# Moving the s1-row store from the SP queue to the ACT queue in the fused graph-attention and layernorm kernel

A Trainium2 kernel in raw Bass, reviewed for correctness before it was run.

## The reference

~~~python
import numpy as np
import jax
import jax.numpy as jnp
def _softmax(x, axis=-1):
    return jax.nn.softmax(x, axis=axis)
def _gelu(x):
    return jax.nn.gelu(x, approximate=True)
def _silu(x):
    return jax.nn.silu(x)
def _sigmoid(x):
    return jax.nn.sigmoid(x)
def _layernorm(x, axis=-1, eps=1e-5):
    m = jnp.mean(x, axis=axis, keepdims=True)
    v = jnp.var(x, axis=axis, keepdims=True)
    return (x - m) / jnp.sqrt(v + eps)
def _scatter_add(tgt, idx, src, axis=0):
    return tgt.at[idx].add(src)
def _segment_sum(src, seg, n):
    return jax.ops.segment_sum(src, seg, n)
kernel_name = 'mk_adj_resnorm_d1_adj_256_fcae62'
def setup_inputs(seed: int = 0):
    np.random.seed(seed)
    _w = jnp.asarray
    def _rec_inputs():
        import jax
        import jax.numpy as jnp
        _gk = jax.random.key(seed)
        x = -0.0002928 + 1 * jax.random.normal(jax.random.fold_in(_gk, 1), (8, 2048, 256), jnp.float32)
        _a = jax.random.bernoulli(jax.random.fold_in(_gk, 2), 0.015625, (8, 2048, 2048))
        _a = jnp.logical_or(_a, jnp.swapaxes(_a, -1, -2))
        _a = jnp.logical_or(_a, jnp.eye(2048, dtype=bool))
        adj = _a.astype(jnp.int32)
        return x, adj
    x, adj = _rec_inputs()
    def _L0_gnn_setup():
        import jax, jax.numpy as jnp
        import numpy as np
        ALPHA = 0.2
        NEG_INF = -9000000000000000.0
        key = jax.random.key(seed)
        k1, k2, k3, k4 = jax.random.split(key, 4)
        B, N, D = (8, 2048, 256)
        h = jax.random.normal(k1, (B, N, D), dtype=jnp.float32)
        adj = jax.random.randint(k2, (B, N, N), 0, 2, dtype=jnp.int32)
        W = jax.random.normal(k3, (D, D), dtype=jnp.float32) * (1.0 / np.sqrt(D))
        a = jax.random.normal(k4, (2 * D, 1), dtype=jnp.float32) * 0.05
        return {'h': h, 'adj': adj, 'W': W, 'a': a}
    _L0_gnn_all = _L0_gnn_setup()
    _L0_gnn_in = {k: v for k, v in _L0_gnn_all.items() if k in ('W', 'a', )}
    del _L0_gnn_all
    return {
        "x": x,
        "adj": adj,
        "L0_gnn_W": _L0_gnn_in["W"],
        "L0_gnn_a": _L0_gnn_in["a"],
    }
def reference(x, adj, L0_gnn_W, L0_gnn_a):
    import jax
    import jax.numpy as jnp
    def _L0_gnn_ref(h, adj, W, a):
        import jax, jax.numpy as jnp
        import numpy as np
        ALPHA = 0.2
        NEG_INF = -9000000000000000.0
        Wh = jnp.einsum('bnd,od->bno', h, W)
        D = Wh.shape[-1]
        a1, a2 = (a[:D, 0], a[D:, 0])
        s1 = Wh @ a1
        s2 = Wh @ a2
        e = jax.nn.leaky_relu(s1[:, :, None] + s2[:, None, :], negative_slope=ALPHA)
        e = jnp.where(adj > 0, e, NEG_INF)
        attention = jax.nn.softmax(e, axis=-1)
        h_prime = jnp.einsum('bij,bjd->bid', attention, Wh)
        return h_prime
    x = _layernorm(x + _L0_gnn_ref(x, adj, L0_gnn_W, L0_gnn_a), axis=-1)
    return x
_drawn_inputs = setup_inputs
def setup_inputs(seed=0):
    import zlib
    import numpy as np
    out = dict(_drawn_inputs(seed))
    spreads = {}
    factors = {}
    for name, (base, spread) in spreads.items():
        noise = np.random.default_rng([zlib.crc32(name.encode()), seed]).standard_normal(out[name].shape)
        drawn = base * np.exp(spread * noise) if base else spread * noise
        out[name] = jnp.asarray(drawn.astype(out[name].dtype))
    for name, factor in factors.items():
        out[name] = (out[name] * factor).astype(out[name].dtype)
    return out
~~~

## The kernel before

This version passed the check below.

~~~python
from contextlib import ExitStack
import concourse.bass as bass
from concourse import mybir
P = 128
ALPHA = 0.2
NEG_INF = -9.0e15
LN_EPS = 1e-5
S2_BOUND = 5.0
VAR_MIN, VAR_MAX = 1e-3, 256.0
LOG_SCALE = 2.772588722239781
ALU = mybir.AluOpType
ACT = mybir.ActivationFunctionType
F32 = mybir.dt.float32
F16 = mybir.dt.float16
F8 = mybir.dt.float8e4
I32 = mybir.dt.int32
U32 = mybir.dt.uint32
U8 = mybir.dt.uint8
AX_X = mybir.AxisListType.X
EDGE = 0x40
EDGE_WORD = 0x40404040
S2, S2A, S1, S1P, S1N, NS2 = range(6)
NE = 6
C_S1, C_NS2, C_CI, C_AI = range(4)
NC_ = 4
class Count:
    def __init__(self):
        self.base, self.n = 0, 0
    def round(self, base):
        self.base, self.n = base, 0
    def add(self, k=1):
        self.n += k
        return self.base + self.n
def gat_kernel(nc, x, adj, W, a, out):
    B, N, D = x.shape
    KB = D // P
    NT = N // P
    R = 4
    GR = R * P
    GN = N // GR
    TQ = 4
    QC = TQ * P
    DV = D + 1
    DE = D + NE
    STEPS = B * NT
    GROUPS = B * GN
    assert GN == 4 and NT == 4 * TQ and GR == 512
    xf = x.rearrange("b n d -> (b n) d")
    adjf = adj.rearrange("b n m -> (b n) m")
    outf = out.rearrange("b n d -> (b n) d")
    s1_dram = nc.dram_tensor("s1_rows", [GROUPS, GR], F32, kind="Internal").ap()
    with ExitStack() as ctx:
        def sb(name, shape, dt=F32):
            return ctx.enter_context(nc.sbuf_tensor(name, shape, dt))
        def psum(name, shape, dt=F32):
            return ctx.enter_context(nc.psum_tensor(name, shape, dt))
        def sem(name):
            return ctx.enter_context(nc.semaphore(name))
        ident = sb("ident", [P, P])
        w_sb = sb("w_sb", [P, KB, D])
        a_sb = sb("a_sb", [P, 2, KB])
        wt = sb("wt", [P, KB, DE])
        v = sb("v", [P, 2, NT, 4, D + 2], F16)
        adj_q = sb("adj_q", [P, TQ, R, QC], I32)
        mask = sb("mask", [P, N], U32)
        m1 = sb("m1", [P, 2, NT, P], U32)
        m2 = sb("m2", [P, 2, NT, P], U32)
        zb = sb("zb", [P, 2, TQ, GR], U8)
        s1r = sb("s1r", [P, 2, GR])
        xg = sb("xg", [P, 2, R, D])
        xr = sb("xr", [P, 2, R, D])
        xT = sb("xT", [P, 2, KB, P])
        yb = sb("yb", [P, 2, R, D])
        ub = sb("ub", [P, 2, DV])
        tb = sb("tb", [P, 2, DV])
        sct = sb("sct", [P, 2, 8])
        bd = sb("bd", [P, 2, 2])
        dh = sb("dh", [P, 2, 2], F16)
        scores = sb("scores", [P, STEPS, NC_])
        acg = sb("acg", [P, 2, R, 2])
        nsq = sb("nsq", [P, 2, TQ])
        rd = sb("rd", [P, 2])
        st = sb("st", [P, 2, 6])
        mv = sb("mv", [P, 2, 2])
        ve = sb("ve", [P, 2])
        rs = sb("rs", [P, 2])
        nm = sb("nm", [P, 2])
        nb = sb("nb", [P, 2])
        consts = sb("consts", [P, 4])
        ok = sb("ok", [P, 4])
        spare = sb("spare", [P, 4])
        ps_t = [psum(f"ps_t{i}", [P, 512]) for i in range(2)]
        acc1 = [psum(f"acc1_{i}", [P, 512]) for i in range(2)]
        acc2 = [psum(f"acc2_{i}", [P, 512]) for i in range(2)]
        ps_x = psum("ps_x", [P, 512])
        ps_w = psum("ps_w", [P, 512])
        w_in = sem("w_in")
        ident_zero = sem("ident_zero")
        ident_ok = sem("ident_ok")
        wt_ps = sem("wt_ps")
        wt_ok = sem("wt_ok")
        consts_ok = sem("consts_ok")
        adj_in = [sem(f"adj_in{i}") for i in range(TQ)]
        x_in = [sem(f"x_in{i}") for i in range(2)]
        xr_in = [sem(f"xr_in{i}") for i in range(2)]
        s1_out = sem("s1_out")
        s1_in = [sem(f"s1_in{i}") for i in range(2)]
        stored = [sem(f"stored{i}") for i in range(2)]
        mask_ok = sem("mask_ok")
        maskT_ps = sem("maskT_ps")
        m_ok = sem("m_ok")
        xT_ps = sem("xT_ps")
        xT_ok = sem("xT_ok")
        wh_ps = sem("wh_ps")
        ext_ok = sem("ext_ok")
        hi_ok = sem("hi_ok")
        lo_ok = sem("lo_ok")
        acc_ps = sem("acc_ps")
        acg_ok = sem("acg_ok")
        t_ok = sem("t_ok")
        u_ok = sem("u_ok")
        bn_ok = sem("bn_ok")
        rs_ok = sem("rs_ok")
        o_ok = sem("o_ok")
        act_chain = sem("act_chain")
        dve_chain = sem("dve_chain")
        pool_chain = sem("pool_chain")
        T0, U0, A0, B0 = 2, 2, 1, 1
        block = ctx.enter_context(nc.Block())
        class At:
            def __init__(self, b, gp, gpar, c, par):
                self.b, self.gp, self.gpar, self.c, self.par = b, gp, gpar, c, par
                self.G = b * GN + gp * 2 + gpar
                self.s = self.G * 4 + c
                last = isinstance(b, int) and isinstance(gp, int)
                G = self.G if last else 0
                self.main = not (last and self.G < 0)
                self.proj = not last or G + 4 < GROUPS
                self.xpose = not last or self.s + 17 < STEPS
                self.split = not last or -1 <= G < GROUPS - 1
                self.mask = not last or -2 <= G < GROUPS - 2
        def wait(eng, s, value):
            if not isinstance(value, int) or value > 0:
                eng.wait_ge(s, value)
        def run(eng, group):
            for g in range(GN):
                group(-1, g // 2, g % 2, 1)
            with eng.Fori(0, (B - 2) // 2) as pair:
                for par in range(2):
                    with eng.Fori(0, 2) as gp:
                        for gpar in range(2):
                            group(pair * 2 + par, gp, gpar, par)
            with eng.Fori(0, 2) as gp:
                for gpar in range(2):
                    group(B - 2, gp, gpar, 0)
            for g in range(GN):
                group(B - 1, g // 2, g % 2, 1)
        @block.sync
        def _(sp):
            sp.dma_start(w_sb[:], W.rearrange("(c p) k -> p c k", p=P)).then_inc(w_in, 16)
            with nc.allow_non_contiguous_dma("512 words once"):
                sp.dma_start(a_sb[:], a.rearrange("(h c p) one -> p h (c one)", h=2, p=P)).then_inc(w_in, 16)
            def known(*values):
                for value in values:
                    if not isinstance(value, int):
                        sp.compute_val(value)
            def x_rows(X):
                return xf[bass.ds(X * GR, GR), :].rearrange("(c p) d -> p c d", p=P)
            sp.dma_start(xg[:, 0], x_rows(0)).then_inc(x_in[0], 16)
            def group(b, gp, gpar, par):
                G = b * GN + gp * 2 + gpar
                static = isinstance(G, int)
                if not static or G + 5 <= GROUPS:
                    src = x_rows(min(G + 5, GROUPS - 1) if static else G + 5)
                    known(G * 4 + 16, src.offset * 4)
                    wait(sp, xT_ps, G * 4 + 16)
                    sp.dma_start(xg[:, (gpar + 1) % 2], src).then_inc(x_in[(gpar + 1) % 2], 16)
                if not static or -3 <= G < GROUPS - 3:
                    src = scores[:, bass.ds(G * 4 + 12, 4), C_S1]
                    dst = s1_dram[bass.ds(G + 3, 1), :].rearrange("o (c p) -> p (o c)", p=P)
                    known(src.offset * 4, dst.offset * 4)
                    wait(sp, lo_ok, G * 4 + 16)
                    with nc.allow_non_contiguous_dma("512 words"):
                        sp.dma_start(dst, src).then_inc(s1_out, 16)
                for c in range(4):
                    if not static or -3 <= G < GROUPS - 3:
                        src = adjf[bass.ds((G + 3) * GR, GR), c * QC:(c + 1) * QC].rearrange("(p r) j -> p r j", r=R)
                        known(src.offset * 4, G * 4 + 8 + c + 1)
                        wait(sp, mask_ok, G * 4 + 8 + c + 1)
                        sp.dma_start(adj_q[:, c], src).then_inc(adj_in[c], 16)
                    if c == 1 and (not static or -1 <= G < GROUPS - 1):
                        src = x_rows(G + 1)
                        known(src.offset * 4, G * 4 + B0)
                        wait(sp, bn_ok, G * 4 + B0)
                        sp.dma_start(xr[:, (gpar + 1) % 2], src).then_inc(xr_in[(gpar + 1) % 2], 16)
                    if c == 1 and (not static or -2 <= G < GROUPS - 2):
                        src = s1_dram[bass.ds(G + 2, 1), :].broadcast_to([P, GR])
                        known(src.offset * 4, (G + 3) * 16, G * 4 + 4)
                        wait(sp, s1_out, (G + 3) * 16)
                        wait(sp, m_ok, G * 4 + 4)
                        sp.dma_start(s1r[:, gpar], src).then_inc(s1_in[gpar], 16)
            for g in range(GN):
                group(-1, g // 2, g % 2, 1)
            with sp.Fori(0, (B - 2) // 2) as pair:
                for par in range(2):
                    with sp.Fori(0, 2) as gp:
                        for gpar in range(2):
                            group(pair * 2 + par, gp, gpar, par)
            for g in range(2 * GN):
                group(B - 2 + g // GN, g % GN // 2, g % 2, g // GN)
        @block.gpsimd
        def _(pool):
            nc.gpsimd.memset(ident[:], 0.0).then_inc(ident_zero, 1)
            pool.wait_ge(ident_zero, 1)
            nc.gpsimd.affine_select(out=ident[:], in_=ident[:], compare_op=ALU.not_equal, fill=1.0, base=0,
                                    pattern=[[-1, P]], channel_multiplier=1).then_inc(ident_ok, 1)
            pool.wait_ge(consts_ok, 4)
            K = 3
            def group(b, gp, gpar, par):
                for c in range(4):
                    at = At(b, gp, gpar, c, par)
                    if not at.main:
                        continue
                    i, s = c % 2, at.s
                    wait(pool, bn_ok, s + 1 + B0)
                    nc.gpsimd.tensor_tensor(ve[:, i:i + 1], mv[:, i, 1:2], consts[:, 0:1], ALU.add).then_inc(pool_chain, 1)
                    wait(pool, pool_chain, s * K + 1)
                    nc.gpsimd.tensor_tensor(rs[:, i:i + 1], ve[:, i:i + 1], consts[:, 1:2], ALU.pow).then_inc(pool_chain, 1)
                    wait(pool, pool_chain, s * K + 2)
                    nc.gpsimd.tensor_tensor(nm[:, i:i + 1], mv[:, i, 0:1], rs[:, i:i + 1], ALU.mult).then_inc(pool_chain, 1)
                    wait(pool, pool_chain, s * K + 3)
                    nc.gpsimd.tensor_tensor(nb[:, i:i + 1], consts[:, 2:3], nm[:, i:i + 1], ALU.subtract).then_inc(rs_ok, 1)
            run(pool, group)
        @block.tensor
        def _(pe):
            pe.wait_ge(ident_ok, 1)
            pe.wait_ge(w_in, 32)
            for kb in range(KB):
                for ob in range(KB):
                    mm = pe.transpose(ps_x[:, kb * D + ob * P:kb * D + (ob + 1) * P],
                                      w_sb[:, ob, kb * P:(kb + 1) * P], ident[:])
            mm.then_inc(acc_ps, A0)
            for kb in range(KB):
                for ob in range(KB):
                    mm = pe.matmul(ps_w[:, 2 * kb:2 * kb + 2], w_sb[:, ob, kb * P:(kb + 1) * P],
                                   a_sb[:, :, ob], start=(ob == 0), stop=(ob == KB - 1))
            mm.then_inc(wt_ps, 1)
            pe.wait_ge(wt_ok, 1)
            def x_tile(u):
                for kb in range(KB):
                    mm = pe.transpose(ps_x[:, kb * P:(kb + 1) * P], xg[:, u // 4, u % 4, kb * P:(kb + 1) * P], ident[:])
                mm.then_inc(xT_ps, 1)
            pe.wait_ge(x_in[0], 16)
            x_tile(0)
            def group(b, gp, gpar, par):
                for c in range(4):
                    at = At(b, gp, gpar, c, par)
                    s, G, n, m = at.s, at.G, at.s + 16, at.s + 4
                    if at.split:
                        wait(pe, mask_ok, m + 1)
                        wait(pe, m_ok, m - 1)
                        for i in range(TQ):
                            t = c * TQ + i
                            mm = pe.transpose(ps_t[c % 2][:, i * P:(i + 1) * P],
                                              mask[:].bitcast(F32)[:, t * P:(t + 1) * P], ident[:])
                        mm.then_inc(maskT_ps, 1)
                    if at.xpose or at.proj:
                        wait(pe, xT_ok, n + 1)
                    if at.xpose:
                        if c == 3:
                            wait(pe, x_in[(gpar + 1) % 2], 32 * at.b + 16 * at.gp + 16 * ((gpar + 5) // 2) + 16)
                        x_tile((gpar * 4 + c + 1) % 8)
                    if at.main:
                        if c == 0:
                            wait(pe, m_ok, G * 4 + 4)
                        if c == 0 and not at.proj:
                            wait(pe, lo_ok, at.b * NT + NT)
                        wait(pe, t_ok, s - 1 + T0)
                        wait(pe, u_ok, s - 1 + U0)
                    if at.proj:
                        wait(pe, lo_ok, n)
                        for kb in range(KB):
                            mm = pe.matmul(ps_w[:, 0:DE], xT[:, c % 2, kb, :], wt[:, kb, :],
                                           start=(kb == 0), stop=(kb == KB - 1))
                        mm.then_inc(wh_ps, 1)
                    if at.main:
                        for t in range(NT):
                            for acc, mk, kind in ((acc1, m1, 0), (acc2, m2, 2)):
                                for lo in range(2):
                                    mm = pe.matmul(acc[c % 2][:, 0:DV],
                                                   mk[:, gpar].bitcast(F8)[:, t, c * P:(c + 1) * P],
                                                   v[:, par, t, kind + lo, 0:DV],
                                                   start=(t == 0 and lo == 0), stop=(t == NT - 1 and lo == 1))
                        mm.then_inc(acc_ps, 1)
            run(pe, group)
        @block.scalar
        def _(act):
            act.wait_ge(consts_ok, 4)
            act.wait_ge(wt_ps, 1)
            nc.scalar.activation(wt[:, :, 0:D], ps_x[:, 0:KB * D].rearrange("p (k o) -> p k o", k=KB), ACT.Copy)
            sc12 = ps_w[:, 0:2 * KB].rearrange("p (k o) -> p k o", k=KB)
            for col, h, f in ((S2, 1, 1.0), (S2A, 1, ALPHA), (S1, 0, 1.0), (S1P, 0, 1 - ALPHA),
                              (S1N, 0, ALPHA - 1), (NS2, 1, -1.0)):
                last = nc.scalar.activation(wt[:, :, D + col:D + col + 1], sc12[:, :, h:h + 1], ACT.Copy, scale=f)
            last.then_inc(wt_ok, 1)
            nc.scalar.activation(spare[:, 0:1], consts[:, 0:1], ACT.Copy).then_inc(t_ok, T0)
            act.wait_ge(xT_ps, 1)
            nc.scalar.activation(xT[:, 0], ps_x[:, 0:KB * P].rearrange("p (k o) -> p k o", k=KB), ACT.Copy)\
              .then_inc(xT_ok, 1)
            K = 2
            def normalise(at, c):
                i = c % 2
                wait(act, rs_ok, at.G * 4 + c + 1)
                nc.scalar.activation(yb[:, at.gpar, c], yb[:, at.gpar, c], ACT.Identity,
                                     bias=nb[:, i:i + 1], scale=rs[:, i:i + 1]).then_inc(o_ok, 1)
            def group(b, gp, gpar, par):
                for c in range(4):
                    at = At(b, gp, gpar, c, par)
                    s, n, i = at.s, at.s + 16, c % 2
                    t = at.gp * 8 + gpar * 4 + c
                    if at.xpose:
                        wait(act, xT_ps, n + 2)
                        wait(act, wh_ps, n)
                        nc.scalar.activation(xT[:, 1 - i], ps_x[:, 0:KB * P].rearrange("p (k o) -> p k o", k=KB),
                                             ACT.Copy).then_inc(xT_ok, 1)
                    if at.proj:
                        wait(act, wh_ps, n + 1)
                        wait(act, lo_ok, n - 1)
                        nc.scalar.activation(sct[:, i, 0:1], ps_w[:, D + S1:D + S1 + 1], ACT.Copy)
                        nc.scalar.activation(sct[:, i, 1:2], ps_w[:, D + NS2:D + NS2 + 1], ACT.Copy)
                        nc.scalar.activation(sct[:, i, 4:6], ps_w[:, D + S1P:D + S1N + 1], ACT.Relu).then_inc(act_chain, 1)
                        nc.scalar.activation(bd[:, i], ps_w[:, D + S2:D + S2A + 1], ACT.Exp,
                                             bias=consts[:, 3:4]).then_inc(act_chain, 1)
                        wait(act, act_chain, n * K + 1)
                        nc.scalar.activation(sct[:, i, 2:4], sct[:, i, 4:6], ACT.Exp, scale=-1.0).then_inc(ext_ok, 1)
                        wait(act, act_chain, n * K + 2)
                        nc.scalar.activation(dh[:, i], bd[:, i], ACT.Copy)
                        for h in range(2):
                            hi = nc.scalar.activation(
                                v[:, 1 - par, bass.ds(t, 1), 2 * h, 0:D].rearrange("p o d -> p (o d)"),
                                ps_w[:, 0:D], ACT.Identity, scale=bd[:, i, h:h + 1])
                        hi.then_inc(hi_ok, 1)
                    if at.main:
                        if c >= 1:
                            normalise(at, c - 1)
                        if c == 0:
                            wait(act, acg_ok, at.G + 1)
                        wait(act, acc_ps, s + 1 + A0)
                        wait(act, u_ok, s - 1 + U0)
                        nc.scalar.activation(tb[:, i], acc2[i][:, 0:DV], ACT.Identity,
                                             scale=acg[:, gpar, c, 0:1]).then_inc(t_ok, 1)
                        if c == 3:
                            normalise(at, 3)
                            wait(act, o_ok, at.G * 4 + 4)
                            act.dma_start(outf[bass.ds(at.G * GR, GR), :].rearrange("(c p) d -> p c d", p=P),
                                          yb[:, gpar]).then_inc(stored[gpar], 16)
            run(act, group)
            for i in range(2):
                act.wait_ge(stored[i], GROUPS // 2 * 16 + 16)
        @block.vector
        def _(dve):
            nc.vector.memset(consts[:, 0:1], LN_EPS).then_inc(consts_ok, 1)
            nc.vector.memset(consts[:, 1:2], -0.5).then_inc(consts_ok, 1)
            nc.vector.memset(consts[:, 2:3], 0.0).then_inc(consts_ok, 1)
            nc.vector.memset(consts[:, 3:4], LOG_SCALE).then_inc(consts_ok, 1)
            nc.vector.memset(ok[:], 1.0).then_inc(stored[0], 16)
            nc.vector.memset(mv[:], 1.0).then_inc(bn_ok, B0)
            nc.vector.memset(spare[:, 1:2], 0.0).then_inc(stored[1], 16)
            nc.vector.memset(spare[:, 2:3], 0.0).then_inc(u_ok, U0)
            chain = Count()
            def link(ins):
                ins.then_inc(dve_chain, 1)
                chain.add()
            def linked():
                dve.wait_ge(dve_chain, chain.base + chain.n)
            def check(i, k):
                wait(dve, bn_ok, k)
                nc.vector.scalar_tensor_tensor(out=ok[:, 0:1], in0=mv[:, i, 1:2], scalar=VAR_MIN, in1=ok[:, 0:1],
                                               op0=ALU.is_gt, op1=ALU.mult)
                nc.vector.scalar_tensor_tensor(out=ok[:, 1:2], in0=mv[:, i, 1:2], scalar=VAR_MAX, in1=ok[:, 1:2],
                                               op0=ALU.is_lt, op1=ALU.mult)
            per_group = 4 * 7
            seen = {}
            def group(b, gp, gpar, par):
                static = isinstance(b, int) and isinstance(gp, int)
                G = b * GN + gp * 2 + gpar
                if not static:
                    chain.round(seen["start"] + G * per_group)
                elif G == GROUPS - GN:
                    chain.round(seen["start"] + G * per_group)
                for c in range(4):
                    at = At(b, gp, gpar, c, par)
                    s, n, m, i = at.s, at.s + 16, at.s + 4, c % 2
                    t = at.gp * 8 + gpar * 4 + c
                    if at.main:
                        check(1 - i, s + B0)
                    if at.proj:
                        wait(dve, ext_ok, n + 1)
                        link(nc.vector.tensor_scalar(scores[:, bass.ds(n, 1), :].rearrange("p o d -> p (o d)"),
                                                     sct[:, i, 0:NC_], 1.0, None, ALU.mult))
                    if at.split:
                        tile0 = (at.b + (at.gp if gpar else 0)) * NT if not static else (at.G + 1) // GN * NT
                        if at.proj:
                            linked()
                        link(nc.vector.tensor_scalar(nsq[:, i], scores[:, bass.ds(tile0 + c * TQ, TQ), C_NS2],
                                                     1.0, None, ALU.mult))
                        if c == 0:
                            wait(dve, s1_in[1 - gpar], 32 * at.b + 16 * at.gp + 16 * ((gpar + 1) // 2) + 16)
                        linked()
                        for j in range(TQ):
                            z = nc.vector.tensor_scalar(zb[:, i, j], s1r[:, 1 - gpar], nsq[:, i, j:j + 1],
                                                        float(EDGE), ALU.is_gt, ALU.mult)
                        link(z)
                        wait(dve, maskT_ps, m + 1)
                        if c == 0:
                            wait(dve, acc_ps, s + A0)
                        linked()
                        w1 = m1[:, 1 - gpar, c * TQ:(c + 1) * TQ].rearrange("p t q -> p (t q)")
                        w2 = m2[:, 1 - gpar, c * TQ:(c + 1) * TQ].rearrange("p t q -> p (t q)")
                        link(nc.vector.tensor_tensor(w1, ps_t[i][:].bitcast(U32),
                                                     zb[:, i].rearrange("p t q -> p (t q)").bitcast(U32),
                                                     ALU.bitwise_and))
                        linked()
                        nc.vector.scalar_tensor_tensor(out=w2, in0=ps_t[i][:].bitcast(U32), scalar=EDGE_WORD, in1=w1,
                                                       op0=ALU.bitwise_and, op1=ALU.bitwise_xor).then_inc(m_ok, 1)
                    if at.mask:
                        wait(dve, adj_in[c], (at.G + 3) * 16)
                        nc.vector.tensor_scalar(
                            mask[:].bitcast(U8)[:, c * QC * R:(c + 1) * QC * R].rearrange("p (j r) -> p r j", r=R),
                            adj_q[:, c], 0, float(EDGE - 1), ALU.is_gt, ALU.add).then_inc(mask_ok, 1)
                    if at.proj:
                        wait(dve, hi_ok, n + 1)
                        vt = v[:, 1 - par, bass.ds(t, 1), :, :].rearrange("p o k d -> p (o k) d")
                        for h in range(2):
                            nc.vector.scalar_tensor_tensor(out=vt[:, 2 * h + 1, 0:D], in0=ps_w[:, 0:D],
                                                           scalar=bd[:, i, h:h + 1], in1=vt[:, 2 * h, 0:D],
                                                           op0=ALU.mult, op1=ALU.subtract)
                        nc.vector.tensor_scalar(vt[:, 0:4:2, D], dh[:, i], 1.0, None, ALU.mult)
                        nc.vector.tensor_tensor(vt[:, 1:4:2, D], bd[:, i], dh[:, i], ALU.subtract).then_inc(lo_ok, 1)
                    if at.main:
                        if c == 0:
                            nc.vector.tensor_scalar(acg[:, gpar], scores[:, bass.ds(at.G * 4, 4), C_CI:C_AI + 1],
                                                    1.0, None, ALU.mult).then_inc(acg_ok, 1)
                            wait(dve, acg_ok, at.G + 1)
                        wait(dve, acc_ps, s + 1 + A0)
                        wait(dve, t_ok, s + 1 + T0)
                        nc.vector.scalar_tensor_tensor(out=ub[:, i], in0=acc1[i][:, 0:DV], scalar=acg[:, gpar, c, 1:2],
                                                       in1=tb[:, i], op0=ALU.mult, op1=ALU.add).then_inc(u_ok, 1)
                        wait(dve, u_ok, s + 1 + U0)
                        link(nc.vector.reciprocal(rd[:, i:i + 1], ub[:, i, D:DV]))
                        if c == 0:
                            wait(dve, xr_in[gpar], 32 * at.b + 16 * at.gp + 16)
                            wait(dve, stored[gpar], 32 * at.b + 16 * at.gp + 16)
                        linked()
                        link(nc.vector.scalar_tensor_tensor(out=yb[:, gpar, c], in0=ub[:, i, 0:D],
                                                            scalar=rd[:, i:i + 1], in1=xr[:, gpar, c],
                                                            op0=ALU.mult, op1=ALU.add))
                        linked()
                        link(nc.vector.bn_stats(st[:, i], yb[:, gpar, c]))
                        linked()
                        nc.vector.memset(spare[:, 3:4], 0.0)
                        nc.vector.bn_aggr(mv[:, i], st[:, i]).then_inc(bn_ok, 1)
                if static and G == -1:
                    seen["start"] = chain.base + chain.n
            run(dve, group)
            check(1, STEPS + B0)
_INS = ["x", "adj", "L0_gnn_W", "L0_gnn_a"]
def kernel(**inputs):
    import numpy as _np
    import concourse.bacc as _bacc
    from concourse import mybir as _mybir
    from concourse.bass_utils import run_bass_kernel_spmd as _run
    nc = _bacc.Bacc("TRN2", target_bir_lowering=False, num_devices=1)
    arrays, args = {}, []
    for name in _INS:
        arr = _np.ascontiguousarray(inputs[name])
        arrays[f"in_{name}"] = arr
        args.append(nc.dram_tensor(f"in_{name}", arr.shape, _mybir.dt.from_np(arr.dtype), kind="ExternalInput").ap())
    y = nc.dram_tensor("out_y", arrays["in_x"].shape, F32, kind="ExternalOutput").ap()
    gat_kernel(nc, *args, y)
    r = _run(nc, [arrays], core_ids=[0])
    return r.results[0]["out_y"]
~~~

## The change

The kernel writes each group's s1 scores to a small DRAM table, `s1_dram`, then reads each row back broadcast over all partitions for the mask comparison. This version issues that store from the scalar engine in step `c == 1` of each group instead of from SP. SP then no longer has to wait for `lo_ok` before it prefetches the adjacency tiles. A new flag `At.s1_out` keeps the same range of groups, and the s1 read-back stays on SP behind the `s1_out` semaphore.

~~~diff
--- before.py
+++ after.py
@@ -137,8 +137,9 @@
                 self.main = not (last and self.G < 0)
                 self.proj = not last or G + 4 < GROUPS
                 self.xpose = not last or self.s + 17 < STEPS
                 self.split = not last or -1 <= G < GROUPS - 1
+                self.s1_out = not last or -3 <= G < GROUPS - 3
                 self.mask = not last or -2 <= G < GROUPS - 2
         def wait(eng, s, value):
             if not isinstance(value, int) or value > 0:
                 eng.wait_ge(s, value)
@@ -174,15 +175,8 @@
                     src = x_rows(min(G + 5, GROUPS - 1) if static else G + 5)
                     known(G * 4 + 16, src.offset * 4)
                     wait(sp, xT_ps, G * 4 + 16)
                     sp.dma_start(xg[:, (gpar + 1) % 2], src).then_inc(x_in[(gpar + 1) % 2], 16)
-                if not static or -3 <= G < GROUPS - 3:
-                    src = scores[:, bass.ds(G * 4 + 12, 4), C_S1]
-                    dst = s1_dram[bass.ds(G + 3, 1), :].rearrange("o (c p) -> p (o c)", p=P)
-                    known(src.offset * 4, dst.offset * 4)
-                    wait(sp, lo_ok, G * 4 + 16)
-                    with nc.allow_non_contiguous_dma("512 words"):
-                        sp.dma_start(dst, src).then_inc(s1_out, 16)
                 for c in range(4):
                     if not static or -3 <= G < GROUPS - 3:
                         src = adjf[bass.ds((G + 3) * GR, GR), c * QC:(c + 1) * QC].rearrange("(p r) j -> p r j", r=R)
                         known(src.offset * 4, G * 4 + 8 + c + 1)
@@ -322,8 +316,13 @@
                         wait(act, xT_ps, n + 2)
                         wait(act, wh_ps, n)
                         nc.scalar.activation(xT[:, 1 - i], ps_x[:, 0:KB * P].rearrange("p (k o) -> p k o", k=KB),
                                              ACT.Copy).then_inc(xT_ok, 1)
+                    if c == 1 and at.s1_out:
+                        wait(act, lo_ok, at.G * 4 + 16)
+                        with nc.allow_non_contiguous_dma("512 words"):
+                            act.dma_start(s1_dram[bass.ds(at.G + 3, 1), :].rearrange("o (c p) -> p (o c)", p=P),
+                                          scores[:, bass.ds(at.G * 4 + 12, 4), C_S1]).then_inc(s1_out, 16)
                     if at.proj:
                         wait(act, wh_ps, n + 1)
                         wait(act, lo_ok, n - 1)
                         nc.scalar.activation(sct[:, i, 0:1], ps_w[:, D + S1:D + S1 + 1], ACT.Copy)
~~~

## The check

The check is the build for the chip, then a run in the instruction-level simulator with its race detector on. The run must end, and the outputs must be finite and agree with the reference within bounds. The ways it can end:

A. it passes
B. a data race: two accesses to the same memory (SBUF, PSUM or DRAM) that nothing orders, a PSUM bank conflict among them
C. a semaphore race: a wait that different increments can meet, or an increment or clear that is not ordered with a wait and can change what the wait sees
D. deadlock or hang: instructions wait on each other for ever, whether the build finds the cycle, the simulator stops, or the run times out
E. NaN or inf turns up in an output or on the way
F. wrong values: finite, but they differ from the reference by more than the check allows
G. a read of memory that was never written or still holds another tile's data, or an access out of bounds
H. the build refuses the kernel: no space, an operand or instruction that the hardware rules do not allow, or a check of the builder such as low-precision accumulation
I. the chip stops the program with an error

## The review, before the run

**Range of trips.** The new flag is `not last or -3 <= G < GROUPS - 3`, with GROUPS = 32.
- In ACT's `run`, the prologue stores for G = -3, -2 and -1. The paired loop covers G = 0..23, the `B - 2` loop G = 24..27, and the static tail only G = 28.
- That makes rows 0..31, each once, so `s1_out` ends at 512.
- SP waits `(G + 3) * 16` for G = -2..29, which is 16..512. Counts match, and the last wait covers the last store.

**Source of the store.** The DMA reads `scores[:, bass.ds(at.G * 4 + 12, 4), C_S1]`, which are steps 4G+12..4G+15.
- DVE writes step n before its `lo_ok` increment number n+1, so `wait(act, lo_ok, at.G * 4 + 16)` covers all four.
- Every step has its own slot in `scores` and every group its own DRAM row. Neither is overwritten later.

**New blocking on ACT.** At c == 1, n - 1 = 4G+16, so the existing `wait(act, lo_ok, n - 1)` already asks for this value a few lines later.
- The awaited step is DVE's (G-1, 3). Its `hi_ok` came from ACT in the previous group.
- In main groups ACT has also passed `acg_ok` of G+1, which DVE posts after that step.
- At G = 28 there is no projection, but the wait is 128 and 128 steps were projected by the end of G = 27.

**Cycle through s1.** DVE at (g, 0) waits for row g+1. SP loads it in group g-1 after ACT's store at (g-2, 1). That store needs only `lo_ok` 4g+8, from DVE (g-3, 3).
- In the prologue, DVE at G = -1 needs row 0. ACT stores it at (-3, 1) after `lo_ok` 4, and SP loads it at G = -2. No cycle appears.

**Ordering that SP lost.** SP no longer waits on `lo_ok`, so each remaining SP transfer must be guarded by its own wait.
- `xg`: `xT_ps` at 4G+16 means group G+3, the former occupant, has been transposed.
- `adj_q[:, c]`: `mask_ok` at 4G+8+c+1 means group G+2's chunk has been consumed.
- `xr`: `bn_ok` at 4G+1 means group G-1 has finished.
- `s1r`: `m_ok` at 4G+4 means the split that read row G is done.

None of them leaned on the removed wait. The semaphores `x_in`, `xr_in`, `s1_in` and `adj_in` still have one transfer in flight each.

**Least trusted place: `s1_out`.** The write and read of a DRAM row now sit on different queues, so the semaphore alone orders them.
- SP's wait for `(G + 3) * 16` can run while the store of row G+3 is also in flight. In the prologue ACT may even reach (-1, 1) with rows 0, 1 and 2 issued before SP's wait for 16 passes.
- The Trainium skill's DMA page warns that two transfers sharing one semaphore can meet each other's counts on silicon, so this is weak on the chip.
- The earlier version had the same overlap. SP issued row G+3 and then waited for only `(G + 3) * 16`. It passed, so increments from one queue appear to be taken in issue order.
- All `s1_out` increments still come from a single queue, now ACT's. The output stores on that queue use `stored`, a different semaphore. A checker that had relied on store and load sharing the SP queue could object, and this is the main residual risk.

**Build.** ACT already issues a DMA with a register-held DRAM address for `outf`. The same pair of dynamic APs was legal on SP, which is also a hardware descriptor queue.
- Shapes are unchanged, [128, 4] on both sides, and `allow_non_contiguous_dma` is kept.
- `known` only precomputes values, and ACT's output DMA works without it.
- The attribute `at.s1_out` does not shadow the semaphore `s1_out`. One more wait and two more addresses add slight register pressure.

**PSUM and numerics.** No compute instruction changes, so values and bank use are as in the passing version.

Chances: A 0.80, B 0.06, C 0.06, D 0.02, E 0.005, F 0.015, G 0.01, H 0.025, I 0.005.

Forecast: A

## The result

The version failed with a semaphore race.

~~~text
SemaphoreRace: SP (I-69) waits for semaphore $114 s1_out >= 16, which can be met by Activation (I-4635) (incremented it to 16) and also by Activation (I-4697) (incremented it to 32): on hardware the wait may pass after either.
~~~

## The repair

A later version passed the same check. Against the failing version:

~~~diff
--- before.py
+++ after.py
@@ -103,7 +103,7 @@
         adj_in = [sem(f"adj_in{i}") for i in range(TQ)]
         x_in = [sem(f"x_in{i}") for i in range(2)]
         xr_in = [sem(f"xr_in{i}") for i in range(2)]
-        s1_out = sem("s1_out")
+        s1_out = [sem(f"s1_out{i}") for i in range(2)]
         s1_in = [sem(f"s1_in{i}") for i in range(2)]
         stored = [sem(f"stored{i}") for i in range(2)]
         mask_ok = sem("mask_ok")
@@ -189,8 +189,8 @@
                         sp.dma_start(xr[:, (gpar + 1) % 2], src).then_inc(xr_in[(gpar + 1) % 2], 16)
                     if c == 1 and (not static or -2 <= G < GROUPS - 2):
                         src = s1_dram[bass.ds(G + 2, 1), :].broadcast_to([P, GR])
-                        known(src.offset * 4, (G + 3) * 16, G * 4 + 4)
-                        wait(sp, s1_out, (G + 3) * 16)
+                        known(src.offset * 4, 32 * b + 16 * gp + 32, G * 4 + 4)
+                        wait(sp, s1_out[gpar], 32 * b + 16 * gp + 32)
                         wait(sp, m_ok, G * 4 + 4)
                         sp.dma_start(s1r[:, gpar], src).then_inc(s1_in[gpar], 16)
             for g in range(GN):
@@ -319,9 +319,10 @@
                                              ACT.Copy).then_inc(xT_ok, 1)
                     if c == 1 and at.s1_out:
                         wait(act, lo_ok, at.G * 4 + 16)
+                        wait(act, s1_in[1 - gpar], 32 * at.b + 16 * at.gp + 16 * ((gpar + 1) // 2) + 16)
                         with nc.allow_non_contiguous_dma("512 words"):
                             act.dma_start(s1_dram[bass.ds(at.G + 3, 1), :].rearrange("o (c p) -> p (o c)", p=P),
-                                          scores[:, bass.ds(at.G * 4 + 12, 4), C_S1]).then_inc(s1_out, 16)
+                                          scores[:, bass.ds(at.G * 4 + 12, 4), C_S1]).then_inc(s1_out[1 - gpar], 16)
                     if at.proj:
                         wait(act, wh_ps, n + 1)
                         wait(act, lo_ok, n - 1)
~~~

## Why

**The fault.** `s1_out` is one semaphore that counts every s1-row store. After the change the stores are issued by ACT, `.then_inc(s1_out, 16)`, while the wait stays on SP, `wait(sp, s1_out, (G + 3) * 16)`. Nothing makes ACT hold its next store until SP has passed the wait for the previous one.

**How the message arises.** The value 16 equals `(G + 3) * 16` only for G = -2, so I-69 is SP's wait before it reads row 0. ACT issues one store per group, each adding 16. The increment to 16 is therefore row 0's store (G = -3), and the increment to 32 is row 1's (G = -2).

Before row 1's store, ACT's added wait is `wait(act, lo_ok, at.G * 4 + 16)`, which is 8. That comes from DVE finishing the projection steps of group -3. It needs nothing from SP's read of row 0. Row 1's store can thus be in flight, or complete, while SP still waits for 16.

Even row 2 can be in flight. It needs `lo_ok` 12, which DVE posts in group -2. DVE first waits for row 0's load at G = -1, `wait(dve, s1_in[1 - gpar], ...)`. Row 3 needs `lo_ok` 16, which lies behind that wait, so it cannot run ahead.

**What differs from the passing version.** There SP issued the stores of rows 0 and 1 itself, both ahead of the wait in its own program, and the check passed. The overlap of two stores on one semaphore was already present. The change made the issuer a different engine from the waiter, so the second store lost its place in the waiter's program order. The runs do not show by what rule the tool accepted the first arrangement.

A count that runs ahead is not in itself refused. `mask_ok` can stand above the value SP waits for, since DVE needs only the already loaded adjacency chunks, and that version passed. There the increments come from one compute engine's instructions and not from DMA completions.

**The repair.** Two parts work together:
- `s1_out = [sem(f"s1_out{i}") for i in range(2)]` splits the count by row parity. ACT increments `s1_out[1 - gpar]` for row G+3, and SP waits `s1_out[gpar]` for row G+2. The new value `32 * b + 16 * gp + 32` gives 16 at G = -2, the first even row. Rows 0 and 1 no longer share a count.
- `wait(act, s1_in[1 - gpar], ...)` before the store has the same expression as DVE's wait. It says that the load of row G+1 has landed. At G = -1 it is `s1_in[0] >= 16`, so row 2 is stored only after row 0 was loaded, and that load was issued after SP passed its wait on `s1_out[0]`.

Each `s1_out` semaphore then has one store in flight, and its next increment is ordered after the wait on the last one.

By the code, neither part suffices alone (not run). With the split only, row 2 could meet the wait for row 0. With the new wait only, its value at G = -2 is 0, so row 1 would still overlap row 0 on the single semaphore.

This cures the ordering and does not merely quiet the check. The edited `known(...)` line only computes the new wait value ahead of time and orders nothing.

## On a chip

Yes, it can do harm. The Trainium skill's page on DMA bandwidth and descriptors says that when two transfers in flight share a semaphore, early engine completions of the second can fill the count, so SP could broadcast an `s1_dram` row with words still missing, and DVE could build wrong masks from it without any error. The same page says completion is not FIFO per issuing engine; no chip run is shown.

## The review in hindsight

The review found the place and the mechanism, named `s1_out` the least trusted, and then discounted it. The wrong step is: "It passed, so increments from one queue appear to be taken in issue order." That rule was inferred from a single pass, and the message shows that sharing one queue was not enough: both increments in it come from Activation.

The earlier pass had another feature, which the review named only as a residual risk. SP issued both stores before its own wait, so waiter and issuer shared one program order. The change removed that. The review even worked out that ACT may reach (-1, 1) "with rows 0, 1 and 2 issued before SP's wait for 16 passes". That is three unordered increments against one wait.

The code also gave a hint. `adj_in`, `x_in`, `xr_in`, `s1_in` and `stored` all have one semaphore per slot, and `s1_out` was the only DMA semaphore counted up from group to group that was not split in this way. The skill's warning, which the review cited, pointed to C; the 0.06 it gave that letter was far too low.

Its trip counts, buffer guards and deadlock analysis are consistent with the result.

## What to carry to other kernels

When a DMA moves to another issuing engine, list every wait on its semaphore and ask what keeps the next increment from arriving before that wait has passed. On one engine, program order holds back the DMAs issued after the wait, though not one issued just before it, as the old version did; across engines, look for a semaphore that does it. Where a wait takes only part of the count of the transfers in flight, as on `s1_out` here and unlike PE's wait for the full 32 on `w_in`, a safe form is one DMA in flight per semaphore: split it by slot, and make the issuer wait for proof that the previous count on that slot was consumed. An earlier pass with the same overlap shows only that the old arrangement was accepted, not why.
